# A change to a kernel

A Trainium2 kernel in raw Bass. Each change is traced through the code before it is run; then its result is given, and at the end why.

## The inputs

From the reference program:

~~~python
kernel_name = 'mk_sandwich_d4_jaxref_r8_c25b3a'
~~~

The reference program's inputs, by name, type and shape:

~~~text
L0_attn_x: float32 [1, 2048, 128]
L0_attn_ln1_w: float32 [128]
L0_attn_ln1_b: float32 [128]
L0_attn_ln2_w: float32 [128]
L0_attn_ln2_b: float32 [128]
L0_attn_time_decay: float32 [128]
L0_attn_time_first: float32 [128]
L0_attn_tmk: float32 [128]
L0_attn_tmv: float32 [128]
L0_attn_tmr: float32 [128]
L0_attn_att_kw: float32 [128, 128]
L0_attn_att_vw: float32 [128, 128]
L0_attn_att_rw: float32 [128, 128]
L0_attn_att_ow: float32 [128, 128]
L0_attn_f_tmk: float32 [128]
L0_attn_f_tmr: float32 [128]
L0_attn_f_kw: float32 [512, 128]
L0_attn_f_rw: float32 [128, 128]
L0_attn_f_vw: float32 [128, 512]
L0_ffn_Win: float32 [128, 64]
L0_ffn_bin_: float32 [64]
L0_ffn_W1: float32 [64, 16]
L0_ffn_b1: float32 [64, 16]
L0_ffn_W2: float32 [64, 16]
L0_ffn_b2: float32 [64]
L0_ffn_Wout: float32 [64, 128]
L0_ffn_bout: float32 [128]
L1_attn_wq: float32 [128, 128]
L1_attn_wk: float32 [128, 128]
L1_attn_wv: float32 [128, 128]
L1_attn_wo: float32 [128, 128]
L1_attn_wg1: float32 [128, 8]
L1_attn_wg2: float32 [8, 128]
L1_attn_norm_w: float32 [128]
L1_ffn_k0: bool [256, 512]
L1_ffn_k1: bool [512, 512]
L1_ffn_k2: bool [512, 128]
L1_ffn_s0: float32 []
L1_ffn_s1: float32 []
L1_ffn_s2: float32 []
L2_attn_in_proj_weight: float32 [3072, 128]
L2_attn_in_proj_bias: float32 [3072]
L2_attn_out_proj_weight: float32 [128, 1024]
L2_attn_out_proj_bias: float32 [128]
L2_ffn_router_w: float32 [64, 128]
L2_ffn_e_bias: float32 [64]
L2_ffn_Wg: float32 [64, 128, 64]
L2_ffn_Wu: float32 [64, 128, 64]
L2_ffn_Wd: float32 [64, 64, 128]
L2_ffn_SWg: float32 [128, 128]
L2_ffn_SWu: float32 [128, 128]
L2_ffn_SWd: float32 [128, 128]
L3_attn_in_proj_w: float32 [512, 128]
L3_attn_conv_w: float32 [256, 1, 4]
L3_attn_conv_b: float32 [256]
L3_attn_x_proj_w: float32 [32, 256]
L3_attn_dt_proj_w: float32 [256, 256]
L3_attn_dt_proj_b: float32 [256]
L3_attn_A_log: float32 [256, 16]
L3_attn_D_param: float32 [256]
L3_attn_out_proj_w: float32 [128, 256]
L3_ffn_gate_w: float32 [16, 128]
L3_ffn_gate_bias: float32 [16]
L3_ffn_w1: float32 [16, 64, 128]
L3_ffn_w2: float32 [16, 128, 64]
L3_ffn_w3: float32 [16, 64, 128]
L3_ffn_ws1: float32 [64, 128]
L3_ffn_ws2: float32 [128, 64]
L3_ffn_ws3: float32 [64, 128]
~~~

## The kernel

This version passes the check below. Parts that the changes do not touch are left out, as marked.

~~~python
from contextlib import ExitStack, contextmanager
import concourse.bass as bass
import numpy as np
from concourse import mybir
P = 128
T = 2048
N = 512
CHUNKS = T // N
TILES = N // P
PAD = 4
LEAD = 3
F32 = mybir.dt.float32
# ... lines 13 to 47 left out
LAST7 = [TURNS7.index((8, c)) for c in range(CHUNKS)]
HALF_LOADED = (None, "row_loaded0", "row_loaded1", "row_loaded2", "row_loaded3")
TURN_BANKS = (2, 3, 6, 7)
ROWS_BEFORE = (512, 512, 64, 64)
# ... lines 52 to 62 left out
BIG = 1e30
C_BANK = 5
# ... lines 65 to 71 stand in the diff
    [("win", 128), ("wout", 128), ("w1", 8), ("b1", 8), ("w2", 8), ("bin", 1), ("b2", 1), ("bout", 1)],
    [("wq", 128), ("wk", 128), ("wv", 1024), ("wg1", 8), ("wg2", 128), ("wo", 128), ("norm_w", 1),
# ... lines 74 to 76 left out
    [("router", 64), ("bias", 64), ("before", 64)],
    [("wx", 256), ("conv", 8), ("wz", 256), ("wbc", 192), ("wdt", 512), ("wout", 256),
     ("conv_b", 2), ("dt_b", 2), ("a_log", 32), ("d", 2)],
    [("router", 16), ("bias", 16), ("before", 64)],
# ... lines 81 to 88 left out
WIDTH = [sum(w for _, w in cols) for cols in LAYOUT]
PAIR = 3 * 128
DERIVED = 1024
ARENA = [4 * 1024, 4 * 1024]
def cols(c, off=0, n=N):
    return bass.ds(c * N + off, n) if not isinstance(c, int) else slice(c * N + off, c * N + off + n)
class Chain:
    def __init__(self, eng, sem):
        self.eng, self.sem, self.n, self.reg = eng, sem, 0, 0
    def __call__(self, ins):
        ins.then_inc(self.sem, 1)
# ... lines 100 to 111 left out
def x_at(layer):
    return CHUNKS * (layer - 2) if layer else 0
# ... lines 114 to 135 left out
def y_before(layer):
    return CHUNKS * (1 + sum(k not in CENTRED for k in range(layer)))
def root5_count(kind, c):
    return CHUNKS * NORM["post5"] + ROOTS5.index((kind, c)) + 1
def post6_count(index, c):
    return CHUNKS * index + 2 * c + 1
def pre7_count(index, c):
    return CHUNKS * index + 2 * c + 2
# ... lines 144 to 148 left out
def used_coef7(use):
    return 18 * (use // 8) + 2 * (use % 8 + 1) + 2
# ... lines 151 to 153 left out
def sandwich(nc, x, out, weights, bools, moe0, moe1, consts, selectors, rope):
    ctx = ExitStack()
    with ctx:
        def sb(name, shape, dt=F32):
            return ctx.enter_context(nc.sbuf_tensor(name, shape, dt))
        names = """w_loaded bools_loaded tables_loaded consts_loaded x_loaded pair_loaded0 pair_loaded1
            out_stored y_ready x_ready h_ready centred sq_act sq_pool var_ready rstd_ready dve_chain
# ... lines 161 to 163 left out
            sq_post0 sq_post1 sq_pre1 sq_pre2 root_bank root_read root_ready x_of0 x_of1 h_of1 h_of2
            nam_s_bank nam_relu nam_used q_bank2 k_bank2 g2_bank k2_ready qc_ready sigq_ready q_used
# ... lines 166 to 174 stand in the diff
        s = {n: ctx.enter_context(nc.semaphore(n)) for n in names}
        resid = sb("resid", [P, T])
# ... lines 177 to 185 left out
        arena = [sb(f"arena{i}", [P, ARENA[i]]) for i in range(2)]
        kbool_words = arena[1][:, 3100:3100 + 896].bitcast(mybir.dt.uint32)
        kbool = arena[1][:, 3100:3100 + 896].bitcast(U8)
# ... lines 189 to 192 left out
        bc_dram = nc.dram_tensor("bc_scratch", (32, T), F32).ap()
        small = sb("small", [P, 64])
        carry = sb("carry", [P, 32])
        ps = ctx.enter_context(nc.psum_tensor("ps", [P, 8, N], F32))
        ident, centring, averaging = (const[:, i * 128:(i + 1) * 128] for i in range(3))
        sel_bc = sel
        def W(layer, name, a=0, b=None):
            lo, hi = AT[layer][name]
            return arena[layer % 2][:, lo + a:(hi if b is None else lo + b)]
        def derived(layer, a, b):
            return arena[layer % 2][:, WIDTH[layer] + a:WIDTH[layer] + b]
        def G(i, c, off=0, n=N):
            return g[:, i, cols(c, off, n)]
        def turned(a, n_experts):
            per_bank = N // n_experts
            at = (a % per_bank) * n_experts
# ... lines 209 to 213 left out
        def H(c):
            return normed[:, cols(c)]
        def fast_states(e):
            home = (1, 3, 10, 5)[e // 2]
# ... lines 218 to 255 left out
        bc_whole = arena[1][0:96, 1024:1024 + T]
# ... lines 257 to 264 left out
        w7_hi = [parts[:, home, at * PAIR:(at + 1) * PAIR] for home, at in split7]
        w7_lo = [parts[:, home, (at + 1) * PAIR:(at + 2) * PAIR] for home, at in split7]
        x7_hi, x7_lo = parts[:, 0, 0:T], parts[:, 1, 0:T]
        score7 = g[:, 12, 1792:2048]
        coef_rows7 = arena[1][0:16, 1024:1024 + T]
        coef7 = (arena[0][:, 1792:2816], arena[0][:, 2816:3840], arena[1][:, 3072:4096], g[:, 9, 0:2 * N])
        routing7 = (arena[0][:, 1792:3840], tmp)
# ... lines 272 to 286 left out
        x_tiles = x.rearrange("(c a p) f -> p c a f", a=TILES, p=P)
        out_tiles = out.rearrange("(c a p) f -> p c a f", a=TILES, p=P)
        x_in = g[:, 11:13, 0:1024]
        carried = carry.rearrange("p (i n) -> p i n", i=2)
        def states(k):
# ... lines 292 to 303 stand in the diff
            return two_halves(tmp if step % 4 < 2 else rstd, step % 2)
        def c_copy(step):
            k = BY_POOL.index(step) % 2
            return sq[:, k * N:(k + 1) * N]
        def by_pool(step):
# ... lines 309 to 314 stand in the diff
            for c in range(CHUNKS):
                sp.dma_start(x_in[:, c // 2, (c % 2) * 512:(c % 2 + 1) * 512]
                             .rearrange("p (a f) -> p a f", a=TILES), x_tiles[:, c]).then_inc(s["x_loaded"], 16)
# ... lines 318 to 320 left out
            for layer in range(LAYERS):
# ... lines 322 to 331 left out
                if layer < 7:
                    sp.dma_start(arena[layer % 2][:, 0:WIDTH[layer]],
                                 weights[:, lo:lo + WIDTH[layer]]).then_inc(s["w_loaded"], 16)
                if layer == 6:
                    sp.wait_ge(s["w_loaded"], 16 * 7)
                    sp.wait_ge(s["coef_ready"], 2)
                    sp.dma_start(arena[1][:, 0:WIDTH[7]],
# ... lines 339 to 347 left out
                if layer == 6:
                    def store_bc(c):
                        sp.wait_ge(s["b_copied"], c + 1)
                        sp.dma_start(bc_dram[:, cols(c)], bc_first[:, cols(c)]).then_inc(s["rows_stored"], 16)
                    def load_c(k):
                        step = BY_POOL[k]
                        if k >= 2:
                            sp.wait_ge(s["hc_pool"], k - 1)
                        sp.dma_start(c_copy(step), bc_dram[step % 16 + 16:step % 16 + 17, cols(step // 16)]
                                     .to_broadcast([P, N])).then_inc(s[f"c_loaded{k % 2}"], 16)
# ... lines 358 to 364 stand in the diff
                            for c in range(1, CHUNKS):
# ... lines 366 to 379 stand in the diff
                                 moe1[0:4, :, :].rearrange("a p n -> p a n")).then_inc(s["pair_loaded0"], 16)
                    sp.dma_start(g[:, 2, 0:4 * PAIR].rearrange("p (a n) -> p a n", a=4),
                                 moe1[4:8, :, :].rearrange("a p n -> p a n")).then_inc(s["pair_loaded1"], 16)
                    for half in range(2):
                        sp.wait_ge(s["ct_ready"], CHUNKS + 2 * half + 2)
                        sp.dma_start(coef_dram[64:80, 2 * half * N:2 * (half + 1) * N],
                                     coef_rows7[:, 2 * half * N:2 * (half + 1) * N]).then_inc(s["rows_stored"], 16)
                        sp.wait_ge(s["rows_stored"], 112 + 16 * half)
# ... lines 388 to 394 stand in the diff
                                sp.wait_ge(s["hs_done"], 2 * STEPS)
                            for j in range(2):
                                row = 64 + 2 * (r - 1) + j
                                sp.dma_start(coef7[use % 4][64 * j:64 * j + 64, :],
                                             coef_dram[row:row + 1, 2 * half * N:2 * (half + 1) * N]
                                             .to_broadcast([64, 2 * N])).then_inc(s[f"row_loaded{use % 4}"], 16)
                            if use == 3:
                                sp.wait_ge(s["gu_split"], FIRST7 + 1)
                                sp.dma_start(staged[8], moe1[8, :, :]).then_inc(s["pair_loaded0"], 16)
                if layer == 5:
# ... lines 405 to 411 left out
                    def load_coef(k, pair):
                        for j in range(2):
                            sp.dma_start(coef_wide[k][64 * j:64 * j + 64, :],
                                         coef_dram[bass.ds(row0 + 2 * pair + j, 1), :].to_broadcast([64, T]))\
                              .then_inc(s[f"row_loaded{k}"], 16)
                    def store_coef(row0, rows, a, b):
                        sp.dma_start(coef_dram[row0:row0 + rows, a:b], coef_rows[0:rows, a:b])\
                          .then_inc(s["rows_stored"], 16)
# ... lines 420 to 432 left out
                    sp.wait_ge(s["rows_stored"], 16)
# ... lines 434 to 441 left out
                    sp.wait_ge(s["rows_stored"], 32)
                    for r in range(1, 5):
                        sp.wait_ge(s["hid_ready"], 4 + 2 * r)
# ... lines 445 to 447 left out
                    sp.wait_ge(s["hid_ready"], 18)
                    load_coef(0, 4)
                    sp.wait_ge(s["hid_ready"], 20)
# ... lines 451 to 463 left out
        def _(pe):
            def mm(o, lhsT, rhs, start=True, stop=True, **kw):
                return nc.tensor.matmul(o, lhsT, rhs, start=start, stop=stop, **kw)
# ... lines 467 to 756 left out
            def third(c):
                bank = centre_free(3, c)
# ... lines 759 to 875 left out
            def experts(layer, n_experts, pairs, order, r0):
# ... lines 877 to 904 left out
                def coef_turn(half):
                    pe.wait_ge(s["coef_ready"], half + 1)
                    if half:
                        pe.wait_ge(s["hid_ready"], 8)
                    for c in (2 * half, 2 * half + 1):
                        for a in range(TILES):
                            at = (c * TILES + a) * n_experts
# ... lines 912 to 914 left out
                def down_early(m):
# ... lines 916 to 918 left out
                    product(ps[:, c, :], SLOTS[r], 256, hid_hi[:, cols(m % 4)], hid_lo[:, cols(m % 4)], r == 0, False)\
                        .then_inc(s["e_done"], 1)
# ... lines 921 to 954 left out
            def var5(kind, c):
                if kind == "post":
                    pe.wait_ge(s["sq_act"], CHUNKS * ACT_SQUARES.index("post5") + c + 1)
                else:
                    pe.wait_ge(s["sq_pool"], CHUNKS * POOL_SQUARES.index("pre6") + c + 1)
                    pe.wait_ge(s["rstd_ready"], root5_count("post", c))
                mm(ps[:, 4 + c, :], averaging, sq[:, cols(c)]).then_inc(s["var_ready"], 1)
# ... lines 962 to 968 stand in the diff
            var5("pre", 0)
            var5("post", 3)
# ... lines 971 to 975 left out
            xs(2)
            xs(3)
# ... lines 978 to 987 stand in the diff
                for i in (1, 0):
                    if i == 0:
                        pe.wait_ge(s["b_copied"], c + 1)
# ... lines 991 to 994 left out
                    last.then_inc(s["dt_bank"], 1)
            pe.wait_ge(s["dl_ready"], 2 * CHUNKS)
            for k in range(2):
                last = mm(ps[:, 0, k * 128:k * 128 + 128], W(6, "wout", k * 128, k * 128 + 128), centring)
            last.then_inc(s["setup_bank"], 1)
# ... lines 1000 to 1005 stand in the diff
                if step:
                    pe.wait_ge(s["hc_ready"], by_dve(step) - 1)
                mm(ps[:, C_BANK, :], row(step % 16 + 16), bc_rows[:, cols(step // 16)]).then_inc(s["cb_bank"], 1)
            def sum_n(step):
                if step % 16 == 0:
                    at_least(pe, s["yg_ready"], step // 16)
                if step % 16 in D_STEPS:
                    i = D_STEPS.index(step % 16)
                    mm(ps[:, i, :], diag_d[:, i, :], G(i, step // 16), False, False, skip_group_check=True)
                if step in BY_POOL:
                    pe.wait_ge(s["hc_pool"], by_pool(step))
                else:
                    pe.wait_ge(s["hc_ready"], by_dve(step))
                for i in range(2):
                    last = mm(ps[:, i, :], ident, with_c(step)[:, i, :], step % 16 == 0, step % 16 == 15,
# ... lines 1021 to 1031 stand in the diff
            def post6_var(c):
                pe.wait_ge(s["sq_act"], post6_count(ACT_SQUARES.index("post6"), c))
                if 0 < c < 3:
                    pe.wait_ge(s["sc_clipped"], 2 + c)
                mm(variance7(c), averaging, squares7).then_inc(s["var_ready"], 1)
            def pre7_var(c):
                pe.wait_ge(s["sq_act"], pre7_count(ACT_SQUARES.index("post6"), c))
                mm(variance7(c), averaging, squares7).then_inc(s["var_ready"], 1)
            def router7(c):
                h(7, c)
                for a in range(TILES):
# ... lines 1043 to 1045 left out
            def coef_turned7(c):
                bank = ps[:, c, :]
# ... lines 1048 to 1052 left out
                for a in range(TILES):
                    at = (c % 2 * TILES + a) * 16
                    last = nc.tensor.transpose(bank[0:16, a * P:(a + 1) * P], coef_out7(c // 2)[:, at:at + 16], ident)
                last.then_inc(s["ct_bank"], 1)
# ... lines 1057 to 1062 stand in the diff
                    sum_n(step - 2)
                if step == STEPS - 2:
                    sum_n(step - 1)
                if c >= 0 and step < STEPS:
                    if n == 3:
                        out_of(c)
                    if n == 6:
                        post6_var(c)
                    if n == 10:
# ... lines 1072 to 1077 stand in the diff
                hi_w, lo_w = w7_hi[r][:, at:at + 128], w7_lo[r][:, at:at + 128]
                mm(o, hi_w, hi, start, False, skip_group_check=True)
                mm(o, hi_w, lo, False, False, skip_group_check=True)
                return mm(o, lo_w, hi, False, stop, skip_group_check=True)
            def gate_up7(n):
# ... lines 1083 to 1086 left out
                if n == 0:
                    pe.wait_ge(s["x_ready"], x_at(7) + 3)
                    pe.wait_ge(s["hc_ready"], by_dve(STEPS - 1))
                elif n == 1:
                    pe.wait_ge(s["sc_clipped"], 5)
                    pe.wait_ge(s["hs_done"], 2 * STEPS)
# ... lines 1093 to 1095 left out
                if n >= 2:
                    pe.wait_ge(s["hid_ready"], TURN7 + n - 1)
                product7(ps[:, ub, :], r, 128, x7_hi[:, cols(c)], x7_lo[:, cols(c)]).then_inc(s["u_bank"], 1)
            def down7(n):
# ... lines 1100 to 1103 left out
                product7(ps[:, c, :], r, 256, hid_hi[:, cols(n % 4)], hid_lo[:, cols(n % 4)], r == 0, r == 8)\
                    .then_inc(s["e_done"], 1)
# ... lines 1106 to 1108 left out
            def post7_var(c):
                pe.wait_ge(s["sq_act"], CHUNKS * (ACT_SQUARES.index("post6") + 2) + c + 1)
                if c == 0:
                    pe.wait_ge(s["sg_ready"], TURN7 + len(TURNS7))
                    pe.wait_ge(s["hid_ready"], TURN7 + len(TURNS7))
# ... lines 1114 to 1151 left out
        def _(act):
            chain = Chain(act, s["act_chain"])
            def f(o, i, func, **kw):
                return nc.scalar.activation(o, i, func, **kw)
# ... lines 1156 to 1251 left out
            def hidden(c, first, end):
                act.wait_ge(s["nam_s_bank"], c + 1)
                for j in range(first, end):
                    if c:
                        act.wait_ge(s["nam_used"], 8 * (c - 1) + j + 1)
                    f(nam_hidden(j), ps[:, NAM_S_BANK, :], ACT.Relu,
                      scale=W(1, "w1", j, j + 1), bias=nam_b1[:, j:j + 1]).then_inc(s["nam_relu"], 1)
# ... lines 1259 to 1384 left out
            def signs1():
# ... lines 1386 to 1388 left out
                for k in range(4):
                    last = f(sign1(k), kbool[:, 1024 + k * 512:1536 + k * 512], ACT.Identity,
                             scale=twice_1, bias=less_1)
# ... lines 1392 to 1394 left out
            def signs2():
                for k in range(4):
                    last = f(sign2[:, k * 128:k * 128 + 128], kbool[:, 3072 + k * 128:3200 + k * 128], ACT.Identity,
                             scale=2.0, bias=less_2[:, k:k + 1])
# ... lines 1399 to 1596 left out
            def y_copy5(c):
                act.wait_ge(s["e_done"], CHUNKS * 32 + c + 1)
                f(y[:, cols(c)], ps[:, c, :], ACT.Copy).then_inc(s["y_ready"], 1)
# ... lines 1600 to 1602 left out
            def root5(kind, c):
                act.wait_ge(s["var_ready"], root5_count(kind, c))
                if kind == "pre":
                    act.wait_ge(s["x_ready"], x_at(6) + c + 1)
                chain(f(rstd[:, cols(c)], ps[:, 4 + c, :], ACT.Ln, bias=eps5))
                chain.wait()
                f(rstd[:, cols(c)], rstd[:, cols(c)], ACT.Exp, scale=-0.5).then_inc(s["rstd_ready"], 1)
# ... lines 1610 to 1622 left out
            act.wait_ge(s["w_loaded"], 7 * 16)
            act.wait_ge(s["a_ready"], 1)
# ... lines 1625 to 1631 stand in the diff
            xs_copied(1)
            root5("pre", 3)
            xs_copied(2)
            xs_copied(3)
            def bc_copied(c):
                act.wait_ge(s["bc_bank"], c + 1)
# ... lines 1638 to 1650 stand in the diff
                    bc_copied(2 + c)
                for i in (1, 0):
                    act.wait_ge(s["dt_clipped"], 2 * c + 2 - i)
                    chain(f(G(8 + i, c), G(8 + i, c), ACT.Exp))
                    chain.wait()
                    f(G(8 + i, c), G(8 + i, c), ACT.Ln, bias=one).then_inc(s["dt_ready"], 1)
            act.wait_ge(s["dl_ready"], 2 * CHUNKS)
            act.wait_ge(s["a_ready"], 3)
# ... lines 1659 to 1668 stand in the diff
                f(carried[:, :, n:n + 1], states(step % 4)[:, :, N - 1:N], ACT.Copy).then_inc(s["carry_saved"], 1)
            def post6_square(c):
                act.wait_ge(s["centred"], CHUNKS * 7 + c + 1)
                f(squares7, centred7(c), ACT.Square).then_inc(s["sq_act"], 1)
            def post6_root(c):
# ... lines 1674 to 1676 left out
                chain(f(roots7, variance7(c), ACT.Ln, bias=eps5))
                chain.wait()
                f(roots7, roots7, ACT.Exp, scale=-0.5).then_inc(s["rstd_ready"], 1)
            def pre7_square(c):
                act.wait_ge(s["x_ready"], x_at(7) + c + 1)
                f(squares7, resid[:, cols(c)], ACT.Square).then_inc(s["sq_act"], 1)
            def pre7_root(c):
                act.wait_ge(s["var_ready"], pre7_count(NORM["post6"], c))
                chain(f(roots7, variance7(c), ACT.Ln, bias=eps5))
                chain.wait()
                f(variance7(c), roots7, ACT.Exp, scale=-0.5).then_inc(s["rstd_ready"], 1)
            def input7_hi(c):
                act.wait_ge(s["h_ready"], h_count(7, c))
                act.wait_ge(s["sum_done"], 16 * c + 16)
                f(x7_hi[:, cols(c)], H(c), ACT.Copy).then_inc(s["x_hi_ready"], 1)
            def sigmoid7(half):
                both = score7[:, half * 128:(half + 1) * 128]
                act.wait_ge(s["sc_clipped"], 2 * half + 4)
                chain(f(both, both, ACT.Exp, scale=-1.0))
                chain.wait()
                chain(f(both, both, ACT.Ln, bias=one))
                chain.wait()
                f(both, both, ACT.Exp, scale=-1.0).then_inc(s["sc_copied"], 1)
            def coef_copied7(c):
                act.wait_ge(s["ct_bank"], CHUNKS + c + 1)
                f(coef_rows7[:, cols(c)], ps[0:16, c, :], ACT.Copy).then_inc(s["ct_ready"], 1)
            def weights7_hi(r):
                if r < 4:
                    act.wait_ge(s["pair_loaded0"], 272)
                elif r < 8:
                    act.wait_ge(s["pair_loaded1"], 288)
                else:
# ... lines 1709 to 1722 stand in the diff
                if n >= 4:
                    act.wait_ge(s["e_done"], TURN7 + n - 3)
                else:
                    act.wait_ge(s["hs_done"], 2 * STEPS)
                f(hid_hi[:, cols(n % 4)], hidden7(n), ACT.Copy).then_inc(s["hh_ready"], 1)
            def y_copy(c):
                act.wait_ge(s["e_done"], TURN7 + LAST7[c] + 1)
                f(y[:, cols(c)], ps[:, c, :], ACT.Copy).then_inc(s["y_ready"], 1)
# ... lines 1731 to 1733 left out
            def post7_root(c):
                act.wait_ge(s["var_ready"], NORM["post7"] * CHUNKS + c + 1)
                chain(f(rstd[:, cols(c)], ps[:, 4 + c, :], ACT.Ln, bias=eps5))
                chain.wait()
                f(rstd[:, cols(c)], rstd[:, cols(c)], ACT.Exp, scale=-0.5).then_inc(s["rstd_ready"], 1)
            for step in range(STEPS):
# ... lines 1740 to 1749 stand in the diff
                    if n == 8:
                        post6_root(c)
# ... lines 1752 to 1799 left out
            for c in range(CHUNKS):
                act.wait_ge(s["raw_ready"], CHUNKS + c + 1)
                f(tmp[:, cols(c)], ps[:, 4 + c, :], ACT.Copy).then_inc(s["back_ready"], 1)
        @block.gpsimd
        def _(pool):
# ... lines 1805 to 1919 left out
            for layer in range(2, LAYERS):
# ... lines 1921 to 1969 left out
                if layer == 6:
                    rest = tmp[0:96, 0:N]
                    mid = tmp[0:96, N:2 * N].bitcast(BF16)[:, 0:N]
                    for c in range(CHUNKS):
                        whole, high = bc_whole[:, cols(c)], bc_rows[:, cols(c)]
                        pool.wait_ge(s["b_copied"], c + 1)
                        pv.tensor_copy(high, whole).then_inc(s["bc_step"], 1)
                        pool.wait_ge(s["bc_step"], 4 * c + 1)
                        pv.tensor_tensor(rest, whole, high, ALU.subtract).then_inc(s["bc_step"], 1)
                        pool.wait_ge(s["bc_step"], 4 * c + 2)
                        pv.tensor_copy(mid, rest).then_inc(s["bc_step"], 1)
                        pool.wait_ge(s["bc_step"], 4 * c + 3)
                        pv.tensor_copy(high[32:64], mid[32:64]).then_inc(s["bc_step"], 1)
                        pv.tensor_tensor(high[64:96], rest[64:96], mid[64:96], ALU.subtract).then_inc(s["bcp_ready"], 1)
                        pool.wait_ge(s["bc_step"], 4 * c + 4)
                        pool.wait_ge(s["bcp_ready"], c + 1)
                    def input7_lo(c):
                        pool.wait_ge(s["x_hi_ready"], 2 * CHUNKS + c + 1)
                        pv.tensor_tensor(x7_lo[:, cols(c)], H(c), x7_hi[:, cols(c)].bitcast(F32), ALU.subtract)\
# ... lines 1989 to 1996 left out
                    def b_times_du(step):
                        if step % 16 == 0:
# ... lines 1999 to 2009 stand in the diff
                        pool.wait_ge(s[f"c_loaded{k % 2}"], 16 * (k // 2 + 1))
                        pool.wait_ge(s["hs_done"], 2 * step + 2)
                        if step >= 4:
                            pool.wait_ge(s["sum_done"], step - 3)
                        pv.tensor_tensor(with_c(step), states(step % 4),
                                         c_copy(step).unsqueeze(1).to_broadcast([P, 2, N]),
                                         ALU.mult).then_inc(s["hc_pool"], 1)
                    for step in range(4):
                        b_times_du(step)
# ... lines 2019 to 2025 stand in the diff
                        if step == 61:
                            weights7_lo(0)
# ... lines 2028 to 2039 left out
        def _(dve):
# ... lines 2041 to 2050 left out
            def boundary(layer):
                for c in range(CHUNKS):
# ... lines 2053 to 2055 left out
                    tt(R(c), R(c), tmp[:, cols(c)], ALU.add).then_inc(s["x_ready"], 1)
# ... lines 2057 to 2076 left out
            for c in range(CHUNKS):
                dve.wait_ge(s["centred"], c + 1)
                tt(mean0[:, cols(c)], y[:, cols(c)], ps[:, 4 + c, :], ALU.subtract)
                v.tensor_copy(R(c), ps[:, 4 + c, :]).then_inc(s["x_ready"], 1)
# ... lines 2081 to 2309 left out
            def add_back(layer, c):
                dve.wait_ge(s["root_ready"], root("post", layer, c) + 1)
                bank = ps[:, centre_bank(layer, c), :]
# ... lines 2313 to 2325 left out
            def lo_of(home, bank, k, done):
                at = slice(k * N, (k + 1) * N)
# ... lines 2328 to 2506 left out
            def glu_early(n):
                r, c = TURNS[n]
                half, at = c // 2, c % 2 * N
# ... lines 2510 to 2599 left out
            v.tensor_scalar(W(6, "a_log"), W(6, "a_log"), 80.0, None, ALU.min).then_inc(s["a_ready"], 1)
            dve.wait_ge(s["a_ready"], 2)
            v.tensor_scalar(neg_a, neg_a, -1.0, None, ALU.mult).then_inc(s["a_ready"], 1)
# ... lines 2603 to 2606 left out
            for c in range(CHUNKS):
                dve.wait_ge(s["xs_ready"], 2 * c + 2)
                for j in range(4):
                    if c == 0 and j % 2 == 1:
                        h_back6(2 + j // 2)
                    for i in range(2):
# ... lines 2613 to 2620 left out
                        else:
                            last.then_inc(s["conv_ready"], 1)
            chain(v.memset(carry[:, :], 0.0))
            def clip_dt(c):
                for i in (1, 0):
                    dve.wait_ge(s["dt_bank"], 2 * c + 2 - i)
                    v.tensor_scalar(G(8 + i, c), ps[:, 4 * i + c, :], W(6, "dt_b", i, i + 1), 80.0, ALU.add, ALU.min)\
                        .then_inc(s["dt_clipped"], 1)
            def deltas(c):
                for i in (1, 0):
                    dve.wait_ge(s["dt_ready"], 2 * c + 2 - i)
                    v.scalar_tensor_tensor(G(4 + i, c), ps[:, 4 * i + c, :], W(6, "dt_b", i, i + 1), G(8 + i, c),
                                           ALU.add, ALU.max).then_inc(s["dl_ready"], 1)
            def delta_times_x(c):
                dve.wait_ge(s["dl_ready"], 2 * c + 2)
                tt(g[:, 6:8, cols(c)], g[:, 4:6, cols(c)], g[:, 0:2, cols(c)]).then_inc(s["du_ready"], 1)
# ... lines 2637 to 2643 left out
            deltas(2)
            deltas(3)
# ... lines 2646 to 2659 stand in the diff
                dve.wait_ge(s["cb_bank"], by_dve(step))
                dve.wait_ge(s["hs_done"], 2 * step + 2)
                if step >= 4:
                    dve.wait_ge(s["sum_done"], step - 3)
                tt(with_c(step), states(step % 4), ps[:, C_BANK:C_BANK + 1, :].to_broadcast([P, 2, N]))\
                    .then_inc(s["hc_ready"], 1)
            def gate(c):
                dve.wait_ge(s["sum_done"], 16 * c + 16)
                tt(g[:, 2:4, cols(c)], ps[:, 0:2, :], g[:, 2:4, cols(c)]).then_inc(s["yg_ready"], 1)
            def add_back6(c):
# ... lines 2670 to 2672 left out
                tt(R(c), R(c), centred7(c), ALU.add).then_inc(s["x_ready"], 1)
            def h_back7(c):
                dve.wait_ge(s["rstd_ready"], pre7_count(NORM["post6"], c))
                tt(H(c), R(c), variance7(c)).then_inc(s["h_ready"], 1)
            def glu7(n):
# ... lines 2678 to 2683 left out
                if r == 0:
                    tt(hidden7(n), silu7(n), prod).then_inc(s["hid_ready"], 1)
                    return
# ... lines 2687 to 2693 stand in the diff
            for k in range(STEPS):
                c, n = k // 16 - 1, k % 16
# ... lines 2696 to 2706 left out
                if k + 1 < STEPS:
                    scan(k + 1)
                if k not in BY_POOL:
# ... lines 2710 to 2736 left out
def kernel(**inputs):
# ... lines 2738 to 2767 left out
    packed = [
# ... lines 2769 to 2785 left out
        dict(wx=L(6, "in_proj_w")[:256].T, conv=tiled(L(6, "conv_w")[:, 0, :]),
             wz=L(6, "in_proj_w")[256:].T,
# ... lines 2788 to 2815 left out
    for part in range(3):
# ... lines 2817 to 2838 left out
~~~

## The check

Each version is built for the chip and then run in the instruction-level simulator with its race detector on. The run must end, and the outputs must be finite and agree with the reference within bounds. A version can fail by a data race, a semaphore race, a deadlock, NaN or inf, wrong values, a read of memory that it has not written, or a refusal by the build. The simulator fills memory that was never written with NaN and refuses most reads of bytes that still belong to an earlier tile. The race detector takes semaphore waits and drains, with what follows from them, as order. Queue order serves between TensorE's matmuls and transposes, except in the row-tile case below; on another engine it does not order a compute instruction's write after an earlier compute instruction's read, whatever the distance. It also counts as data races, when nothing orders them, two engines on one PSUM bank and 32-partition quadrant, reads included; two matmuls from different row tiles of one tiling mode into one bank and quadrant; and two Pool instructions in which different Q7 cores both read or both write the same 16 partitions, the cores being counted from each operand's start partition. A wait on an engine's compute instruction covers its earlier compute instructions. Most reads of SBUF or PSUM bytes last written under another tensor's name are refused, padding included.

## Change 1, to the kernel above

~~~diff
--- before.py
+++ after.py
@@ -65,7 +65,10 @@
 DA_BANKS = (2, 3, 6)
 STEPS = 16 * CHUNKS
 D_STEPS = (7, 11)
-BY_POOL = [s for s in range(STEPS) if s % 16 in (1, 3, 6, 8, 11, 13)]
+BY_POOL = [s for s in range(STEPS - 1) if s % 2 == 1]
+BY_PE = [s for s in range(STEPS) if s % 16 in (6, 10, 14)]
+B_ROWS = [s for s in range(STEPS) if s not in BY_PE]
+B_LOADED = 16 * len(B_ROWS) // 4
 LAYOUT = [
     [("kw", 128), ("vw", 128), ("rw", 128), ("ow", 128), ("frw", 128), ("fkw", 512), ("fvw", 512),
      ("vec", 12)],
@@ -166,9 +169,9 @@
             gate_ready decay2_ready m_ready md_ready me_ready s_ready rs_ready vb_bank vb_used v_copied
             in_pool kr_ready st_ready qm_ready qm_used og_ready nrm_ready a1_bank a1_relu a2_bank a2_relu
             comb_bank comb_ready sc_bank coef_ready ct_bank ct_ready g_bank u_bank sg_ready t_ready
-            hid_ready e_done rows_stored row_loaded0 row_loaded1 a_ready xs_bank xs_ready conv_ready
-            xa_ready z_bank z_ready dt_bank dt_ready dl_ready du_ready bc_bank bc_step dt_clipped bcp_ready b_copied
-            cb_bank da_ready db_ready hs_done hc_ready hc_pool c_loaded0 c_loaded1 sum_done carry_saved
+            hid_ready e_done rows_stored row_loaded0 row_loaded1 a_ready in_bank xs_ready conv_ready
+            za_ready dt_bank dt_ready dl_ready du_ready bc_bank bc_step dt_clipped bcp_ready b_copied
+            cb_bank da_ready db_ready hs_done hc_ready hc_pool c_loaded0 c_loaded1 sum_done carry_saved x_parts dut_bank x_bank
             x_hi_ready x_split gu_hi_ready gu_split d_hi_ready d_split hh_ready hl_ready sc_copied qr_ready
             a1_split a2_split yg_ready sum_ready back_ready setup_bank setup_read setup_done c_read comb_in
             signed sc_clipped row_loaded2 row_loaded3 mean_added""".split()
@@ -292,12 +295,22 @@
             home = g[:, 11, :] if k < 2 else y
             return home[:, 2 * (k % 2) * N:2 * (k % 2 + 1) * N].rearrange("p (i n) -> p i n", i=2)
         def decays(step, i):
-            return ps[:, DA_BANKS[(2 * step + i) % 3], :]
+            return inflow(step)[:, i, :] if step in BY_PE else flow_bank(step, i)
+        def flow(step, i):
+            return flow_bank(step, i) if step in BY_PE else inflow(step)[:, i, :]
         def two_halves(home, k):
             return home[:, 2 * k * N:2 * (k + 1) * N].rearrange("p (i n) -> p i n", i=2)
-        def b_copy(step):
-            home = arena[0][:, 1792:3840] if step < 48 else g[:, 8, :]
-            return home[:, step % 4 * N:(step % 4 + 1) * N]
+        def b_copy(use):
+            return arena[0][:, 1792 + use % 4 * N:1792 + (use % 4 + 1) * N]
+        def du_turned(c, a, i):
+            at = c % 2 * 1024 + a * 2 * P + i * P
+            return g[:, 8, at:at + P]
+        def b_diag(step):
+            use = BY_PE.index(step) % 2
+            return arena[1][:, 3072 + use * N:3072 + (use + 1) * N]
+        b_by_token = arena[1][:, 128:384]
+        def flow_bank(step, i):
+            return ps[:, DA_BANKS[(2 * step + i) % 3], :]
         def inflow(step):
             return two_halves(g[:, 10 if step % 4 < 2 else 9, :], step % 2)
         def with_c(step):
@@ -309,6 +322,14 @@
             return sum(k <= step for k in BY_POOL)
         def by_dve(step):
             return step + 1 - by_pool(step)
+        def by_pe(step):
+            return sum(k <= step for k in BY_PE)
+        def of_rows(step):
+            return step + 1 - by_pe(step)
+        def turned_parts(c, part):
+            return 1 + part if c == 0 else 3 + 5 * (c - 1) + 3 + part
+        def diag_parts(step):
+            return 3 + 5 * (step // 16) + BY_PE.index(step) % 3 + 1
         block = ctx.enter_context(nc.Block())
         @block.sync
         def _(sp):
@@ -358,7 +379,6 @@
                     store_bc(0)
                     sp.wait_ge(s["rows_stored"], 48)
                     for step in range(STEPS):
-                        k = step % 4
                         if step == 4:
                             load_c(0)
                             load_c(1)
@@ -366,14 +386,14 @@
                                 store_bc(c)
                         if step == 16:
                             sp.wait_ge(s["rows_stored"], 96)
-                        if step == 48:
-                            sp.wait_ge(s["dl_ready"], 2 * CHUNKS)
-                        if step >= 4:
-                            sp.wait_ge(s["db_ready"], step - 3)
-                        sp.dma_start(b_copy(step), bc_dram[step % 16:step % 16 + 1, cols(step // 16)].to_broadcast([P, N]))\
-                          .then_inc(s[f"row_loaded{k}"], 16)
-                        if step - 7 in BY_POOL[:-2]:
-                            load_c(by_pool(step - 7) + 1)
+                        if step not in BY_PE:
+                            use = of_rows(step) - 1
+                            if use >= 4:
+                                sp.wait_ge(s["db_ready"], use - 3)
+                            sp.dma_start(b_copy(use), bc_dram[step % 16:step % 16 + 1, cols(step // 16)]
+                                         .to_broadcast([P, N])).then_inc(s[f"row_loaded{use % 4}"], 16)
+                        if step - 6 in BY_POOL[:-2]:
+                            load_c(by_pool(step - 6) + 1)
                 if layer == 7:
                     sp.wait_ge(s["centred"], CHUNKS * 7 + 3)
                     sp.dma_start(g[:, 3, 0:4 * PAIR].rearrange("p (a n) -> p a n", a=4),
@@ -388,7 +408,7 @@
                         for r in range(1, 9):
                             use = 8 * half + r - 1
                             if use < 4:
-                                sp.wait_ge(s[f"row_loaded{use}"], ROWS_BEFORE[use] + 256)
+                                sp.wait_ge(s[f"row_loaded{use}"], ROWS_BEFORE[use] + B_LOADED)
                             else:
                                 sp.wait_ge(s["hid_ready"], TURN7 + used_coef7(use - 4))
                             if use == 3:
@@ -962,7 +982,7 @@
             def xs(c):
                 h(6, c)
                 for i in range(2):
-                    mm(ps[:, 4 * i + c, :], W(6, "wx", i * 128, i * 128 + 128), H(c)).then_inc(s["xs_bank"], 1)
+                    mm(ps[:, 4 * i + c, :], W(6, "wx", i * 128, i * 128 + 128), H(c)).then_inc(s["in_bank"], 1)
             experts(5, 64, 32, 0, 0)
             pe.wait_ge(s["w_loaded"], 7 * 16)
             var5("post", 2)
@@ -978,10 +998,9 @@
             for c in range(CHUNKS):
                 pe.wait_ge(s["xs_ready"], 2 * c + 2)
                 for i in range(2):
-                    mm(ps[:, 4 * i + c, :], W(6, "wz", i * 128, i * 128 + 128), H(c)).then_inc(s["z_bank"], 1)
+                    mm(ps[:, 4 * i + c, :], W(6, "wz", i * 128, i * 128 + 128), H(c)).then_inc(s["in_bank"], 1)
             for c in range(CHUNKS):
-                pe.wait_ge(s["z_ready"], 2 * c + 2)
-                pe.wait_ge(s["xa_ready"], 2 * c + 2)
+                pe.wait_ge(s["za_ready"], 4 * c + 4)
                 for k in range(2):
                     last = mm(ps[0:96, c, :], W(6, "wbc", k * 96, k * 96 + 96), G(k, c), k == 0, k == 1)
                 last.then_inc(s["bc_bank"], 1)
@@ -1000,6 +1019,35 @@
             pe.wait_ge(s["tables_loaded"], 32)
             def row(n):
                 return sel_bc[:, n, :]
+            def b_turned():
+                for c in range(CHUNKS):
+                    for a in range(TILES):
+                        at = 256 + (c * TILES + a) * 16
+                        last = mm(ps[:, 0, at:at + 16], bc_whole[:, c * N + a * P:c * N + (a + 1) * P], ident[0:96, 0:16])
+                last.then_inc(s["dut_bank"], 1)
+            def du_into(bank, c, half):
+                for a in (2 * half, 2 * half + 1):
+                    for i in range(2):
+                        at = (a % 2 * 2 + i) * P
+                        last = nc.tensor.transpose(ps[:, bank, at:at + P], g[:, 6 + i, c * N + a * P:c * N + (a + 1) * P],
+                                                   ident)
+                last.then_inc(s["dut_bank"], 1)
+            def du_turn(c, half):
+                pe.wait_ge(s["du_ready"], c + 1)
+                if c >= 2:
+                    pe.wait_ge(s["x_ready"], x_at(7) + c - 1)
+                if half:
+                    pe.wait_ge(s["x_parts"], turned_parts(c, 1))
+                du_into(4, c, half)
+            def inflow_by_pe(step):
+                c = step // 16
+                pe.wait_ge(s["x_parts"], diag_parts(step))
+                for i in range(2):
+                    pe.wait_ge(s["hs_done"], 2 * step + i - 2)
+                    for a in range(TILES):
+                        last = mm(flow(step, i)[:, a * P:(a + 1) * P], du_turned(c, a, i),
+                                  b_diag(step)[:, a * P:(a + 1) * P])
+                    last.then_inc(s["x_bank"], 1)
             def spread_c(step):
                 if step % 16 == 0:
                     pe.wait_ge(s["bcp_ready"], step // 16 + 1)
@@ -1021,11 +1069,17 @@
                               skip_group_check=True)
                 last.then_inc(s["sum_done"], 1)
             spread_c(0)
+            b_turned()
+            pe.wait_ge(s["du_ready"], 1)
+            du_into(4, 0, 0)
+            du_into(7, 0, 1)
             pe.wait_ge(s["setup_read"], SETUP["mo_ready"])
             def out_of(c):
                 pe.wait_ge(s["yg_ready"], c + 1)
                 if c:
                     pe.wait_ge(s["x_ready"], x_at(7) + c)
+                if c < 3:
+                    pe.wait_ge(s["x_parts"], turned_parts(min(c + 1, 3), 2))
                 for k in range(2):
                     last = mm(centred7(c), wout_centred[:, k * 128:k * 128 + 128], G(2 + k, c), k == 0, k == 1)
                 last.then_inc(s["centred"], 1)
@@ -1057,6 +1111,8 @@
             pe.wait_ge(s["w_loaded"], 16 * LAYERS)
             for step in range(STEPS):
                 c, n = step // 16 - 1, step % 16
+                if step + 1 in BY_PE:
+                    inflow_by_pe(step + 1)
                 if step - 3 in BY_POOL:
                     sum_n(step - 3)
                 if step >= 2 and step - 2 not in BY_POOL:
@@ -1072,6 +1128,8 @@
                         pre7_var(c)
                     if n == 13 and c < 2:
                         router7(c)
+                if c < 2 and n in (11, 15):
+                    du_turn(c + 2, n // 15)
                 if step + 1 < STEPS and step + 1 not in BY_POOL:
                     spread_c(step + 1)
             def product7(o, r, at, hi, lo, start=True, stop=True):
@@ -1625,7 +1683,7 @@
             f(neg_a, W(6, "a_log"), ACT.Exp).then_inc(s["a_ready"], 1)
             def xs_copied(c):
                 for i in range(2):
-                    act.wait_ge(s["xs_bank"], 2 * c + i + 1)
+                    act.wait_ge(s["in_bank"], 2 * c + i + 1)
                     f(g[:, 8 + i, cols(c, LEAD)], ps[:, 4 * i + c, :], ACT.Copy).then_inc(s["xs_ready"], 1)
             xs_copied(0)
             root5("pre", 2)
@@ -1638,13 +1696,13 @@
                 f(bc_whole[:, cols(c)], ps[0:96, c, :], ACT.Copy).then_inc(s["b_copied"], 1)
             for c in range(CHUNKS):
                 for i in range(2):
-                    act.wait_ge(s["z_bank"], 2 * c + i + 1)
-                    f(G(2 + i, c), ps[:, 4 * i + c, :], ACT.Silu).then_inc(s["z_ready"], 1)
+                    act.wait_ge(s["in_bank"], 2 * CHUNKS + 2 * c + i + 1)
+                    f(G(2 + i, c), ps[:, 4 * i + c, :], ACT.Silu).then_inc(s["za_ready"], 1)
                 if c >= 2:
                     bc_copied(c - 2)
                 for i in range(2):
                     act.wait_ge(s["conv_ready"], 2 * c + i + 1)
-                    f(G(i, c), G(4 + i, c), ACT.Silu, bias=W(6, "conv_b", i, i + 1)).then_inc(s["xa_ready"], 1)
+                    f(G(i, c), G(4 + i, c), ACT.Silu, bias=W(6, "conv_b", i, i + 1)).then_inc(s["za_ready"], 1)
             use_log_exp()
             for c in range(CHUNKS):
                 if c < 2:
@@ -1659,10 +1717,24 @@
             def state_step(step):
                 c, n = step // 16, step % 16
                 for i in range(2):
-                    if 2 * step + i >= 3:
+                    if step in BY_PE:
+                        act.wait_ge(s["hs_done"], 2 * step - 6)
+                    elif 2 * step + i >= 3:
                         act.wait_ge(s["hs_done"], 2 * step + i - 2)
                     f(decays(step, i), G(4 + i, c), ACT.Exp,
                       scale=neg_a[:, n + 16 * i:n + 16 * i + 1]).then_inc(s["da_ready"], 1)
+            def du_copied(c, half):
+                act.wait_ge(s["dut_bank"], 2 * c + half + 2)
+                at = c % 2 * 1024 + half * N
+                f(g[:, 8, at:at + N], ps[:, 7 if (c, half) == (0, 1) else 4, :], ACT.Copy).then_inc(s["x_parts"], 1)
+            def diag_of_b(step):
+                act.wait_ge(s["x_parts"], 1)
+                if by_pe(step) > 2:
+                    act.wait_ge(s["x_bank"], 2 * (by_pe(step) - 2))
+                for a in range(TILES):
+                    at = (step // 16 * TILES + a) * 16 + step % 16
+                    last = f(b_diag(step)[:, a * P:(a + 1) * P], ident, ACT.Copy, scale=b_by_token[:, at:at + 1])
+                last.then_inc(s["x_parts"], 1)
             def save_carry(step):
                 n = step % 16
                 act.wait_ge(s["hs_done"], 2 * step + 2)
@@ -1709,14 +1781,14 @@
                     act.wait_ge(s["pair_loaded0"], 288)
                     act.wait_ge(s["gu_split"], FIRST7 + 4)
                 if r == 0:
-                    act.wait_ge(s["db_ready"], 48)
+                    act.wait_ge(s["db_ready"], of_rows(47))
                 f(w7_hi[r], staged[r], ACT.Copy).then_inc(s["gu_hi_ready"], 1)
             def silu(n):
                 act.wait_ge(s["g_bank"], TURN7 + n + 1)
                 if n >= 2:
                     act.wait_ge(s["hid_ready"], TURN7 + n - 1)
                 else:
-                    act.wait_ge(s["db_ready"], STEPS)
+                    act.wait_ge(s["db_ready"], len(B_ROWS))
                 f(silu7(n), ps[:, 4 if n % 2 == 0 else 7, :], ACT.Silu).then_inc(s["sg_ready"], 1)
             def hidden_hi(n):
                 act.wait_ge(s["hid_ready"], TURN7 + n + 1)
@@ -1740,10 +1812,20 @@
                 c, n = step // 16 - 1, step % 16
                 state_step(step)
                 if step == 1:
+                    act.wait_ge(s["dut_bank"], 1)
+                    f(b_by_token, ps[:, 0, 256:512], ACT.Copy).then_inc(s["x_parts"], 1)
+                    du_copied(0, 0)
+                    du_copied(0, 1)
                     act.wait_ge(s["setup_bank"], SETUP["mo_bank"])
                     f(wout_centred, ps[:, 0, 0:256], ACT.Copy).then_inc(s["setup_read"], 1)
                 if step >= 2:
                     save_carry(step - 2)
+                if step + 3 in BY_PE:
+                    diag_of_b(step + 3)
+                if n == 13 and c < 2:
+                    du_copied(c + 2, 0)
+                if n == 1 and 0 <= c < 3:
+                    du_copied(c + 1, 1)
                 if c >= 0:
                     if n == 6:
                         post6_square(c)
@@ -1999,11 +2081,12 @@
                             pool.wait_ge(s["du_ready"], step // 16 + 1)
                         if step == 2:
                             pool.wait_ge(s["dl_ready"], 2 * CHUNKS)
-                        pool.wait_ge(s[f"row_loaded{step % 4}"], ROWS_BEFORE[step % 4] + 16 * (step // 4 + 1))
+                        use = of_rows(step) - 1
+                        pool.wait_ge(s[f"row_loaded{use % 4}"], ROWS_BEFORE[use % 4] + 16 * (use // 4 + 1))
                         if step >= 4:
                             pool.wait_ge(s["hs_done"], 2 * step - 6)
                         pv.tensor_tensor(inflow(step), g[:, 6:8, cols(step // 16)],
-                                         b_copy(step).unsqueeze(1).to_broadcast([P, 2, N]),
+                                         b_copy(use).unsqueeze(1).to_broadcast([P, 2, N]),
                                          ALU.mult).then_inc(s["db_ready"], 1)
                     def states_times_c(step):
                         k = by_pool(step) - 1
@@ -2019,7 +2102,7 @@
                     for step in range(STEPS):
                         if step in BY_POOL:
                             states_times_c(step)
-                        if step + 4 < STEPS:
+                        if step + 4 in B_ROWS:
                             b_times_du(step + 4)
                         if step in (32, 48):
                             input7_lo(step // 16 - 2)
@@ -2646,14 +2729,17 @@
             chain.wait()
             def scan(step):
                 n = step % 16
-                dve.wait_ge(s["db_ready"], step + 1)
+                if step not in BY_PE:
+                    dve.wait_ge(s["db_ready"], of_rows(step))
                 if step >= 4:
                     dve.wait_ge(s["carry_saved"], step - 3)
                     if step - 4 in BY_POOL:
                         dve.wait_ge(s["hc_pool"], by_pool(step - 4))
                 for i in range(2):
                     dve.wait_ge(s["da_ready"], 2 * step + i + 1)
-                    ins = v.tensor_tensor_scan(states(step % 4)[:, i, :], decays(step, i), inflow(step)[:, i, :],
+                    if step in BY_PE:
+                        dve.wait_ge(s["x_bank"], 2 * by_pe(step) + i - 1)
+                    ins = v.tensor_tensor_scan(states(step % 4)[:, i, :], decays(step, i), flow(step, i),
                                                carry[:, n + 16 * i:n + 16 * i + 1], ALU.mult, ALU.add)
                     ins.then_inc(s["hs_done"], 1)
             def times_c(step):
@@ -2687,7 +2773,7 @@
                 tt(prod, silu7(n), prod).then_inc(s["t_ready"], 1)
                 use = 8 * (c // 2) + r - 1
                 if c % 2 == 0:
-                    dve.wait_ge(s[f"row_loaded{use % 4}"], ROWS_BEFORE[use % 4] + 256 + 32 * (use // 4 + 1))
+                    dve.wait_ge(s[f"row_loaded{use % 4}"], ROWS_BEFORE[use % 4] + B_LOADED + 32 * (use // 4 + 1))
                 dve.wait_ge(s["t_ready"], TURN7 - CHUNKS + n - 2 * (c // 2) - 1)
                 tt(hidden7(n), prod, coef7[use % 4][:, c % 2 * N:(c % 2 + 1) * N]).then_inc(s["hid_ready"], 1)
             scan(0)
~~~

### Trace

1. Hunks in order.
- Constants: `BY_POOL` becomes the odd steps below 63. `BY_PE` is n in (6, 10, 14). `B_ROWS` is the rest, with `B_LOADED`.
- Names: xs_bank, z_bank, xa_ready and z_ready go. in_bank, za_ready, x_parts, dut_bank and x_bank come.
- Views: `decays`/`flow` swap homes on PE steps. `b_copy` stays in arena[0] 1792:3840. `du_turned` is in g[:,8], `b_diag` in arena[1] 3072:4096, `b_by_token` in arena[1] 128:384.
- SP: B rows only for `B_ROWS`; `load_c` moves from step-7 to step-6; the coef7 threshold changes.
- PE: merged in_bank/za_ready, `b_turned` (bank 0), `du_into` (banks 4, 7), `inflow_by_pe` (banks 2, 3, 6), an extra wait in `out_of`.
- ACT: decays guard, `du_copied`, `diag_of_b`, db_ready counts.
- Pool: uses instead of steps. DVE: scan waits.

2. Counts. `BY_POOL` has 31 entries (1..61), `BY_PE` 12, `B_ROWS` 52. B_LOADED = 16*52//4 = 208, which is 13 loads of 16 on each row_loaded semaphore, matching uses 0..51 modulo 4. The last `load_c` comes at step 63: step-6 = 57, by_pool(57)+1 = 30, the last index. Loads 0 and 1 come at step 4 and load 2 at step 7, so none is missing. The semaphore total grows by one; it cannot be formed from the printed names.

3. Merged semaphores. `xs` gives 8 in_bank increments and z the next 8; ACT waits `2 * CHUNKS + 2 * c + i + 1`, from 9. za_ready per chunk is two z and two xa, both on ACT in that order, so `4 * c + 4` means both pairs.

4. x_parts order on ACT. Step 1 gives 1 (b_by_token), 2 and 3 (du chunk 0). Steps 3, 7, 11 give 4, 5, 6; step 13 gives 7; step 17 gives 8; steps 19, 23, 27 give 9..11; step 29 gives 12; step 33 gives 13. `diag_parts`: 6→4, 14→6, 22→9, 38→14. `turned_parts`: (1,1)=7, (1,2)=8, (2,2)=13, (3,2)=18. All agree. dut_bank: b_turned 1, (0,0) 2, (0,1) 3, (1,0) 4, matching `2 * c + half + 2`.

5. `b_turned`: does PE know that all of bc_whole is written? The earlier dt loop waits `b_copied, c + 1` up to 4. The product [96,128].T @ ident[0:96,0:16] gives B by token at 256+(c*4+a)*16, and `diag_of_b` reads (step//16*4+a)*16+n: equal. Every matmul starts in bank 0 with its own columns; clearing bits leaves data, as the Trainium skill's PSUM page states. ACT reads bank 0 after dut_bank 1, and PE writes bank 0 again only after `setup_read`, which ACT gives after its read. Banks 4 and 7 held dt; PE has waited dl_ready 8.

6. Flow banks. For step 6, i=0, index 12 uses DA_BANKS[0]; its prior user is index 9, and PE waits hs_done 10. ACT for step 7, i=1 (index 15, the same bank) waits hs_done 13, which is past scan half 12. ACT's decays go into inflow slot step%4 after `hs_done, 2 * step - 6` = 6 for step 6, so scan 2 has read it; Pool's next write there, step 10, would be a PE step, and step 18 (after 14) waits hs_done 30. The scan has one PSUM input either way, as a VectorE instruction needs.

7. g[:,8]. Chunk 2's copy at ACT step 29 overwrites chunk 0. It waits dut_bank 6 from PE step 27, issued after inflow 14; matmuls complete in program order by the TensorE page, so the reads are done. Deltas of g[:,8] finished before dl_ready 8, which ACT waited on. Layer 7's `silu` waits g_bank, and no gate/up product is in the PE loop as printed, so inflow 62 lies before it.

8. `b_diag` against coef7[2], the same words. SP's own wait for use 2 is only row_loaded2. Can its DMA overtake inflow 62? SP first waits `ct_ready, CHUNKS + 2`, from ACT after ct_bank. The PE loop body is fully printed and has no `coef_turned7`, so that transpose comes after inflow 62 on PE. The same chain serves b_copy against coef7[0] and coef7[1]: scan(62) and scan(63) consume the last rows. Here sums 62 and 63 come after the loop; the exact order with `coef_turned7` is left out. ACT's rewriting of a diag buffer waits `x_bank, 2 * (by_pe(step) - 2)`, exactly the use two back.

9. Bank 4 shared with centred7. du_turn(2,0) at PE step 27 waits x_ready of chunk 0's add-back; pre7_var(0) at step 26 already needed it. out_of(1) at step 35 waits x_parts 13, ACT step 33, which needs PE step 31. No cycle. out_of(2) at 51 needs 18, ACT step 49, PE step 47.

10. Deadlock around inflow. PE step 9 waits hs_done 19, half of scan 9, needing da(9), db_ready and hc_pool for step 5; Pool step 5 needs sum 1, done at PE step 4. ACT step 13 waits PE step 11, which needs scans through 9, times_c(8) and Pool step 7. Sums run at even steps in pairs (1,2), (3,4), with 59, 60, 61 at step 62, so order is kept.

11. Chunk boundary. Step 15 is now a Pool step, so sum 15 moves to PE step 18, behind `spread_c(18)` at step 17, which needs times_c(16). `gate(0)` waits sum_done 16. If DVE calls it at n == 0 the engines would block; at n == 1 or later times_c(16) is already issued. That call is left out, so no fault can be claimed.

12. Unseen neighbours. The home of bc_rows, of coef_out7 and the moment routing7 uses arena[0] are left out. b_copy now stays in arena[0] past step 48, and b_diag and b_by_token occupy arena[1]; WIDTH[7] = 96 leaves 128:384 clear of the weight load. No printed line contradicts these homes.

13. Weighing. No printed line fails. The riskiest new access is b_diag/b_copy under the coef7 loads, closed by `sp.wait_ge(s["ct_ready"], CHUNKS + 2 * half + 2)`. Remaining doubt: the gate's position (deadlock) and scratch homes left out. The forecast is a pass, with moderate confidence.

Verdict before the run: it passes the check (chance of passing: 66 in 100).

### Result

The version passed the check. It also gave the right result on a Trainium2 chip.

## Why change 1 passed

A near version deadlocked:

~~~text
DeadlockException: Deadlock detected!
simulate(): machine quiescent with 31 timeline(s) still parked — deadlock:
  The program has branches, so an instruction said to be still to come may never run.
  Core 0: PL is stuck at I-5853 (EventSemaphore, just before kernel.py:2097): c_loaded0 (Sem224) is 240 and must be >= 256. Everything found on this core that adds to it has run; SP I-351 (DMACopy, kernel.py:377) is the last in program order.
  Core 0: DVE is stuck at I-7779 (EventSemaphore, just before kernel.py:2127): cb_bank (Sem218) is 32 and must be >= 33. PE I-2529 (Matmult, kernel.py:486) would add 1, but comes 2 instructions after I-2526, where PE is stuck.
[cut]
~~~

From that version to this one:

~~~diff
--- before.py
+++ after.py
@@ -393,6 +393,6 @@
                             sp.dma_start(b_copy(use), bc_dram[step % 16:step % 16 + 1, cols(step // 16)]
                                          .to_broadcast([P, N])).then_inc(s[f"row_loaded{use % 4}"], 16)
-                        if step - 7 in BY_POOL[:-2]:
-                            load_c(by_pool(step - 7) + 1)
+                        if step - 6 in BY_POOL[:-2]:
+                            load_c(by_pool(step - 6) + 1)
                 if layer == 7:
                     sp.wait_ge(s["centred"], CHUNKS * 7 + 3)
~~~

The easiest place to break is the end of the C-row prefetch on SP. `BY_POOL` is now the odd steps 1 to 61, 31 products, so Pool needs `load_c(0)` to `load_c(30)`. The loop runs `for step in range(STEPS)`, to step 63. With `step - 6 in BY_POOL[:-2]` the last eligible step is 57, so SP reaches `load_c(30)` at step 63: by_pool(57) + 1 = 30.

The near version tested `step - 7`. Its last load would fall at step 64, outside the loop, so `load_c(30)` was never issued. The message shows this. Pool's product for step 61 is k = 30 and waits for `c_loaded0` 16 * (30 // 2 + 1) = 256, while only 15 even loads, 240, had run. PE's `sum_n(61)` then waits for `hc_pool`, likely where PE was stuck. `spread_c(63)`, which would give `cb_bank` 33, stands behind it, and DVE waits.

The old list ended 56, 59, 61, so its last load came at 56 + 7 = 63; that protected `step - 7` there. The rule comes from the code: every count waited for needs an instruction that runs and adds it.

The trace in hindsight. The forecast was right. Step 2 decided it: it ran the prefetch to its end, "57, by_pool(57)+1 = 30, the last index", which is the place the near version broke.

Step 8 is false in "scan(62) and scan(63) consume the last rows": Pool's `b_times_du` reads `b_copy`, step 62 is in `BY_PE` and has no row, and the last four uses, 48 to 51, belong to steps 59, 60, 61 and 63.

Steps 8, 11 and 12 rested partly on left-out lines: the place of `coef_turned7`, the place of `gate`, and scratch homes. The pass shows that the gate does not block and that no scratch conflict was reported in the simulator.

To carry over. When a change alters the list of steps that a prefetch follows at a fixed lag, work out the last issue by hand: last eligible step plus lag must lie inside the loop, or what is left must be issued after it, and the loads on each semaphore, at 16 each, must add up to the consumer's final wait on it.
